# A change to a kernel

A Trainium2 kernel in raw Bass. Each change is traced through the code before it is run; then its result is given, and at the end why.

## The inputs

From the reference program:

~~~python
kernel_name = 'mk_gnn_ffn_d1_gnn_r8_43dfc2'
~~~

The reference program's inputs, by name, type and shape:

~~~text
x: float32 [12500, 256]
src: int32 [212500]
dst: int32 [212500]
edge_weight: float32 [212500]
L0_gnn_W: float32 [256, 256]
L0_gnn_b: float32 [256]
L0_ffn_gamma: float32 [256]
L0_ffn_beta: float32 [256]
L0_ffn_Wr: float32 [256, 8]
L0_ffn_br: float32 [8]
L0_ffn_W1: float32 [8, 256, 512]
L0_ffn_b1: float32 [8, 512]
L0_ffn_W2: float32 [8, 512, 256]
L0_ffn_b2: float32 [8, 256]
~~~

## The kernel

This version passes the check below. Parts that the changes do not touch are left out, as marked.

~~~python
import itertools
import concourse.bass as bass
from concourse import mybir
from contextlib import ExitStack
f32 = mybir.dt.float32
bf16 = mybir.dt.bfloat16
i32 = mybir.dt.int32
ALU = mybir.AluOpType
ACT = mybir.ActivationFunctionType
AX = mybir.AxisListType
class Steps:
    def __init__(self, engine, semaphore):
        self.engine, self.semaphore = engine, semaphore
        self.before, self.base, self.n = 0, 0, 0
    def __call__(self, instruction, held=None):
        self.n += 1
        instruction.then_inc(self.semaphore, 1)
        self.engine.wait_ge(self.semaphore, self.base + self.n)
        if held is not None:
            self.engine.sem_inc(held, 1)
    def enter(self, i, first, per_round):
        self.before, self.base, self.n, self.per_round = self.before + self.n, 0, 0, per_round
        self.base = (i - first) * per_round + self.before
    def leave(self, rounds):
        assert self.n == self.per_round, (self.n, self.per_round)
        self.before, self.base, self.n = self.before + rounds * self.per_round, 0, 0
        self.base = self.before
        self.before = self.before
    def straight(self):
        self.base = self.before
def ceil_div(a, b):
    return -(-a // b)
def _prod(shape):
    n = 1
    for s in shape:
        n *= s
    return n
# ... lines 38 to 53 left out
def gnn_moe(nc, x, src, dst, edge_weight, gnn_W, gnn_b, gamma, beta, Wr, br, W1, b1_cols, W2, b2, out):
    P = 128
    N, D = x.shape
    E_EDGES = src.shape[0]
    NE, _, H = W1.shape
    KD, KH = D // P, H // P
    EPS = 1e-5
    R = 125
    TILES = N // R
    PAIRS = TILES // 2
    assert TILES * R == N and TILES % 2 == 0 and TILES <= P
    R0, T0 = 125, 4
    ROUNDS0 = N // (R0 * T0)
    COLS = E_EDGES // P
    TAIL = E_EDGES - COLS * P
    BC, SUBS = 13, 4
    RC = BC * SUBS
    ROUNDS = ceil_div(COLS + 1, RC)
    EC = ROUNDS * RC
    assert ROUNDS % 2 == 0 and 0 < TAIL < P
    TILE_SCALE, TILE_SHIFT = 8389, 20
    assert all(n * TILE_SCALE >> TILE_SHIFT == n // R for n in (0, R - 1, R, N - R, N - 1)) and R * TILE_SCALE - (1 << TILE_SHIFT) >= 16
    assert 2 * N * (R * TILE_SCALE - (1 << TILE_SHIFT)) < 2 * R * TILE_SCALE
    NOBUCKET, NODES, EARLY = 127, 1 << 14, 2 * RC
    assert N <= NODES - 2 * P and NOBUCKET * R + R <= NODES
    DIGITS = 4
    HB_ = ceil_div(TILES, 2 * DIGITS) * 2
    BANKS = 4
    PB = SUBS // BANKS
    XW = PB * BC * HB_
    assert XW <= 512 and TILES % 2 == 0
    SL = 40
    MW = 2 * SL + 1
    CPT = 18
    CAP = CPT * P
    FREE = CAP - SL
    GT = 256
    PART_PAIRS = [6, 8, 8, 8, 8, 7, 5]
    PARTS = [(sum(PART_PAIRS[:i]), sum(PART_PAIRS[:i + 1])) for i in range(len(PART_PAIRS))]
    assert PARTS[-1][1] == PAIRS
    def groups_of(a, b):
        return (2 * (b - a) * 2 * R + NE * (GT - 1)) // GT
    NG = [groups_of(*part) for part in PARTS]
    G0 = [sum(NG[:i]) for i in range(len(PARTS) + 1)]
    GROUPS = sum(NG)
    SLOTS = (GROUPS + GROUPS % 2) * GT
    MAXT = max(2 * (b - a) for a, b in PARTS)
    LATER, MOST = 2, 4
# ... lines 102 to 110 left out
    TAIL_GROUPS = STEP_GROUPS[-1][2:] + list(range(g, GROUPS))
    STEP_GROUPS[-1] = STEP_GROUPS[-1][:2]
    RING, YR, OR = 12, 9, 12
    assert max(PART_PAIRS) + LATER + 1 <= RING
    FREE_ROW = 4
    assert not {p % RING for p in range(*PARTS[-1])} & set(range(FREE_ROW // 2, FREE_ROW // 2 + 6))
    def part_of(p):
        return next(i for i, (a, b) in enumerate(PARTS) if a <= p < b)
    ctx = ExitStack()
    with ctx:
        def sb(name, shape, dt=f32):
            return ctx.enter_context(nc.sbuf_tensor(name, shape, dt))
        def sem(name):
            return ctx.enter_context(nc.semaphore(name))
        def sem2(name):
            return [sem(f"{name}{s}") for s in range(2)]
        features = nc.dram_tensor("features", [N, D], f32, kind="Internal").ap()
        sums = nc.dram_tensor("sums", [(NOBUCKET + 1) * P, D], f32, kind="Internal").ap()
        edge_lists = nc.dram_tensor("edge_lists", [TILES * CAP, 2], f32, kind="Internal").ap()
        residual = nc.dram_tensor("residual", [N, D], f32, kind="Internal").ap()
        expert_in = nc.dram_tensor("expert_in", [SLOTS, D], f32, kind="Internal").ap()
        expert_out = nc.dram_tensor("expert_out", [SLOTS, D], f32, kind="Internal").ap()
        ident, lower, ones, iota_row = sb("ident", [P, P]), sb("lower", [P, P]), sb("ones", [P, P]), sb("iota_row", [P, P])
        zeros = sb("zeros", [P, D])
        Wr_sb = sb("Wr_sb", [P, KD, NE])
        rows = sb("rows", [P, 3, D])
        br_row = sb("br_row", [P, NE])
        eps = sb("eps", [P, 1])
        group_ids = sb("group_ids", [1, GROUPS], i32)
        logits = sb("logits", [R, TILES, NE])
        slot = sb("slot", [R, TILES, 2], i32)
        gate = sb("gate", [R, 2, TILES])
        small0 = sb("small0", [P, 64])
        small = sb("small", [R, 64])
        ARENA = 43840
        U = sb("U", [P, ARENA])
        ps = ctx.enter_context(nc.psum_tensor("ps", [P, 8, 512], f32))
# ... lines 148 to 162 left out
        def in_pairs(z):
            return z.rearrange("p c (h f) -> p c h f", f=2)
        M_bf = M.rearrange("p c w -> p (c w)").bitcast(bf16).rearrange("p (c w) -> p c w", c=RC)
        words_f = [w.bitcast(f32) for w in (word0, word1)]
        LB = len(listed)
# ... lines 168 to 177 left out
        tok_ring = U[:, 0:RING * 2 * D].rearrange("p (r d) -> p r d", d=D)
# ... lines 179 to 185 left out
        out_ring = gathered[:, 0:2 * OR, :]
        onehot_rows = onehot_w.rearrange("p c r -> p (c r)")[:, 0:4 * 4 * D].rearrange("p (r d) -> p r d", d=D)
        y_ring = ([tok_ring[:, FREE_ROW + 4 * r:FREE_ROW + 4 * r + 4, :] for r in range(3)] + [gathered[:, 2 * OR + 4 * r:2 * OR + 4 * r + 4, :] for r in range(2)]
                  + [onehot_rows[:, 4 * r:4 * r + 4, :] for r in range(4)])
        assert len(y_ring) == YR and 2 * OR + 8 <= 2 * CPT
        edge_wf = edge_w.bitcast(f32)
        KM = 2 * MAXT
        (eq, score, oh12, rdata, rreset, rcum, rlog) = carve(
            sb("route", [R, MAXT * NE * 3 + KM * NE + 3 * NE * (KM + 1)]),
            [((MAXT, NE), f32), ((MAXT, NE), f32), ((KM, NE), f32), ((NE, KM + 1), f32), ((NE * (KM + 1),), bf16),
             ((NE, KM + 1), f32), ((MAXT, NE), f32)])
        m1, m2, pick = sb("m1", [R, MAXT]), sb("m2", [R, MAXT]), sb("pick", [R, MAXT])
        falling = sb("falling", [R, NE])
        rsmall = sb("rsmall", [R, 3, NE])
        rcount = sb("rcount", [R, NE], i32)
        AGG, TOKT, LOGIT, XT, HB, YB = 0, 2, 3, 4, 5, 7
        (s_const_ld, s_src_ld, s_edge_ld, s_pool_const, s_zero, s_cleared, s_held) = map(
            sem, "s_const_ld s_src_ld s_edge_ld s_pool_const s_zero s_cleared s_held".split())
        s_dve, s_pool = sem("s_dve"), sem("s_pool")
        (s_ready, s_digits, s_spread, s_eq4, s_ohp, s_before, s_prod, s_word_f, s_word, s_digit_up, s_digit, s_slot_of, s_oh, s_at, s_m1, s_m, s_main, s_lists,
         s_room) = map(sem, (
             "s_ready s_digits s_spread s_eq4 s_ohp s_before s_prod s_word_f s_word s_digit_up s_digit s_slot_of s_oh s_at s_m1 s_m s_main s_lists "
             "s_room").split())
        s_list_st = [sem(f"s_list_st{s}") for s in range(LB)]
        s_over, s_over_ps, s_flag = map(sem, "s_over s_over_ps s_flag".split())
# ... lines 211 to 221 left out
        s_gathered, s_x_ld, s_res_st = map(sem2, "s_gathered s_x_ld s_res_st".split())
# ... lines 223 to 228 left out
        s_fetch_ld, s_out_st = ([sem(f"{name}{r}") for r in range(OR)] for name in ("s_fetch_ld", "s_out_st"))
        s_out = sem("s_out")
        def hold(engine, semaphore, value):
            engine.wait_ge(semaphore, value)
            engine.sem_inc(s_held, 1)
        x_rounds = x.rearrange("(t p) d -> p t d", p=R0)
        feat_rounds = features[0:N, :].rearrange("(t p) d -> p t d", p=R0)
        list_words = edge_lists.bitcast(i32).rearrange("r w -> (r w)").rearrange("(t p w) -> p t w", t=TILES, p=P)
        list_rows = edge_lists.rearrange("r w -> (r w)").rearrange("(r w) -> r w", w=D)
        x_tiles = x.rearrange("(t p) d -> p t d", p=R)
        out_tiles = out.rearrange("(t p) d -> p t d", p=R)
        res_tiles = residual.rearrange("(t p) d -> p t d", p=R)
        in_rows = expert_in.rearrange("(g p) d -> p g d", p=P)
        out_rows = expert_out.rearrange("(g p) d -> p g d", p=P)
        W1_e = W1.rearrange("e (k p) h -> p (e k) h", p=P)
        W2_e = W2.rearrange("e (k p) d -> p (e k) d", p=P)
        W1_3, W2_3 = W1_all.rearrange("p (k h) -> p k h", h=H), W2_all.rearrange("p (k d) -> p k d", d=D)
        LAST_PAIR = PAIRS - 1
        TAILS = len(TAIL_GROUPS)
        TAKES_FIRST = 6
        def finals_by(n):
            return min(max(0, min(2 * (n - 3), TAKES_FIRST)) + max(0, (n - 7) * 13 // 8), PARTS[-2][0])
        def halves(groups):
            k = min(2, ceil_div(len(groups), 2))
            return groups[:k], groups[k:]
        def records_at(t):
            return (t % 6) * CPT
        def ring(p):
            return 2 * (p % RING)
        def in_part_sent(p):
            part = part_of(p)
            return s_sent[part], 64 * PART_PAIRS[part]
        def overflowed(engine):
            engine.wait_ge(s_flag, 1)
            return engine.value_load(flag[0:1, 0:1], min_val=0, max_val=2 * P)
        block = ctx.enter_context(nc.Block())
        @block.sync
        def _(sp):
            sp.wait_ge(s_zero, 1)
            for raw, arr, landed in ((src_raw, src, s_src_ld), (dst_raw, dst, s_edge_ld), (w_raw, edge_weight, s_edge_ld)):
                sp.dma_start(raw[:, 0:COLS], arr[0:COLS * P].rearrange("(p c) -> p c", p=P)).then_inc(landed, 16)
                sp.dma_start(raw[0:TAIL, COLS:COLS + 1],
                             arr[COLS * P:E_EDGES].rearrange("(p c) -> p c", c=1)).then_inc(landed, 16)
            sp.dma_start(Wg[:, :, :], gnn_W.rearrange("(k p) n -> p k n", p=P)).then_inc(s_const_ld, 16)
            sp.dma_start(Wr_sb[:, :, :], Wr.rearrange("(k p) n -> p k n", p=P)).then_inc(s_const_ld, 16)
            for k, row in enumerate((gnn_b, gamma, beta)):
                sp.dma_start(rows[:, k, :], row.partition_broadcast(P)).then_inc(s_const_ld, 16)
            sp.dma_start(br_row[:, :], br.partition_broadcast(P)).then_inc(s_const_ld, 16)
            def clear_lists(landed):
                whole = list_rows.shape[0] // P
                sp.dma_start(list_rows[0:whole * P, :].rearrange("(t p) w -> p t w", p=P),
                             zeros[:, None, :].broadcast_to([P, whole, D])).then_inc(landed, 16)
                sp.dma_start(list_rows[whole * P:list_rows.shape[0], :],
                             zeros[0:list_rows.shape[0] - whole * P, :]).then_inc(landed, 16)
            clear_lists(s_cleared)
            def load_round0(i, h, first):
                if not first:
                    sp.wait_ge(s_xn0, i - 1)
                sp.dma_start(xin[h], x_rounds[:, bass.ds(i * T0, T0), :]).then_inc(s_xin[h], 16)
            def zero_slots(i):
                sp.dma_start(in_rows[:, bass.ds(i * 4, 4), :],
                             zeros[:, None, :].broadcast_to([P, 4, D])).then_inc(s_exp_zero, 16)
            load_round0(0, 0, True)
            load_round0(1, 1, True)
            ZPR = 3
# ... lines 294 to 318 left out
            def load_records(p):
                if p >= 2:
                    sp.wait_ge(s_split, p - 1)
                sp.dma_start(rec[p % 2].rearrange("p (t c) f -> p t (c f)", t=2), list_words[:, 2 * p:2 * p + 2, :]).then_inc(s_rec_ld[p % 2], 16)
            def load_group(g):
# ... lines 324 to 329 left out
                if g >= 2:
                    sp.wait_ge(s_xT_ps, g - 1)
                sp.dma_start(xs[:, 2 * h:2 * h + 2, :], in_rows[:, g * 2:g * 2 + 2, :]).then_inc(s_ld1[h], 16)
                if g >= 2:
                    sp.wait_ge(s_y, g - 1)
                sp.dma_start(b2g[:, h:h + 1, :], b2[bass.ds(e, 1), :].partition_broadcast(P)).then_inc(s_ld2[h], 16)
            def load_x(p):
                h = p % 2
                if p >= 2:
                    sp.wait_ge(s_res_st[h], 16 * (p // 2))
                sp.dma_start(xpair[0:R, 2 * h:2 * h + 2, :], x_tiles[:, 2 * p:2 * p + 2, :]).then_inc(s_x_ld[h], 16)
            def store_residual(p):
                h = p % 2
                sp.wait_ge(s_tok, p + 1)
                sp.dma_start(res_tiles[:, 2 * p:2 * p + 2, :], xpair[0:R, 2 * h:2 * h + 2, :]).then_inc(s_res_st[h], 16)
            def load_final(j):
                r = j % OR
                sp.wait_ge(s_res_st[j % 2], 16 * (j // 2 + 1))
                if j >= OR:
                    sp.wait_ge(s_out_st[r], 16 * (j // OR))
                sp.dma_start(out_ring[0:R, 2 * r:2 * r + 2, :], res_tiles[:, 2 * j:2 * j + 2, :]).then_inc(s_fetch_ld[r], 16)
            def store_final(j):
                r = j % OR
                sp.wait_ge(s_out, j + 1)
                sp.dma_start(out_tiles[:, 2 * j:2 * j + 2, :], out_ring[0:R, 2 * r:2 * r + 2, :]).then_inc(s_out_st[r], 16)
            load_records(0)
            load_records(1)
            load_x(0)
            load_x(1)
            def load_expert(e):
                sp.dma_start(W1_3[:, e * KD:(e + 1) * KD, :], W1_e[:, e * KD:(e + 1) * KD, :]).then_inc(s_weights, 16)
                sp.dma_start(W2_3[:, e * KH:(e + 1) * KH, :], W2_e[:, e * KH:(e + 1) * KH, :]).then_inc(s_weights, 16)
                sp.dma_start(b1_all[:, e * KH:(e + 1) * KH], b1_cols[e, :, :]).then_inc(s_weights, 16)
# ... lines 363 to 379 left out
            STORED = 4
            def finish_pairs(a, b):
                for j in range(a, b):
                    store_final(j)
                    if OR <= j + OR - STORED < PAIRS:
                        load_final(j + OR - STORED)
# ... lines 386 to 394 left out
                finish_pairs(finals_by(n), finals_by(n + 1))
                if 4 <= n + 2 < TAILS:
                    load_group(TAIL_GROUPS[n + 2])
            finish_pairs(finals_by(TAILS), PAIRS)
            for r in range(OR):
                uses = ceil_div(PAIRS - r, OR)
                sp.wait_ge(s_out_st[r], 16 * uses)
        @block.gpsimd
        def _(pool):
            q = nc.gpsimd
            own = Steps(pool, s_pool)
            q.memset(ident[:, :], 0.0)
            q.memset(ones[:, :], 1.0)
            q.iota(list_base[:, 0:1], pattern=[[0, 1]], base=FREE, channel_multiplier=CAP, allow_small_or_imprecise_dtypes=True)
            q.iota(list_base[:, 1:2], pattern=[[0, 1]], base=0, channel_multiplier=CAP, allow_small_or_imprecise_dtypes=True)
            for s in range(2):
                q.memset(room[s][:, :], float(FREE))
            own(q.iota(iota_row[:, :], pattern=[[1, P]], base=0, channel_multiplier=0, allow_small_or_imprecise_dtypes=True))
            q.affine_select(out=ident[:, :], in_=ident[:, :], compare_op=ALU.not_equal, fill=1.0,
                            base=0, pattern=[[-1, P]], channel_multiplier=1)
            own(q.affine_select(out=lower[:, :], in_=ones[:, :], compare_op=ALU.is_gt, fill=0.0,
                                base=0, pattern=[[1, P]], channel_multiplier=-1))
            pool.sem_inc(s_pool_const, 1)
            def append(k, s):
                b, same_side = s % LB, (s - 2) % LB
                hold(pool, s_lists, k * SUBS + (s + 1))
                if not (isinstance(k, int) and k == 0 and s < 2):
                    hold(pool, s_list_st[same_side], k * (SUBS // LB * 16) + (s + 2) // LB * 16)
                q.indirect_dma_start(out=edge_lists, out_offset=bass.IndirectOffsetOnAxis(ap=list_at[b][0:TILES, 0:1], axis=0),
                                     in_=listed[b][0:TILES, :].bitcast(f32), in_offset=None,
                                     compute_op=ALU.bypass).then_inc(s_list_st[b], 16)
            pool.wait_ge(s_cleared, 16 * 2)
            for s in range(SUBS):
                append(0, s)
# ... lines 429 to 431 left out
            for s in range(2):
                pool.wait_ge(s_hw_st[s], 16 * ROUNDS0)
            def column(c, first):
                hold(pool, s_column, c + 1)
                q.indirect_dma_start(out=c_feat[:, :], out_offset=None, in_=features[:, :],
                                     in_offset=bass.IndirectOffsetOnAxis(ap=c_dst[:, 0:1], axis=0),
                                     compute_op=ALU.bypass).then_inc(s_feat_ld, 16)
                q.indirect_dma_start(out=c_sum[:, :], out_offset=None, in_=sums[:, :],
                                     in_offset=bass.IndirectOffsetOnAxis(ap=c_src[:, 0:1], axis=0),
                                     compute_op=ALU.bypass).then_inc(s_sum_ld, 16)
                hold(pool, s_column_sum, c + 1)
                q.indirect_dma_start(out=sums[:, :], out_offset=bass.IndirectOffsetOnAxis(ap=c_src[:, 0:1], axis=0),
                                     in_=c_sum[:, :], in_offset=None, compute_op=ALU.bypass).then_inc(s_column_st, 16)
            with pool.If(overflowed(pool) > 0):
                q.iota(c_row[:, :], pattern=[[0, TILES]], base=0, channel_multiplier=1)
                q.iota(c_node[:, :], pattern=[[R, TILES]], base=0, channel_multiplier=1).then_inc(s_sum_words, 1)
                pool.wait_ge(s_sums_zero, 16 * (NOBUCKET + 1) // 4)
                column(0, True)
                with pool.Fori(1, COLS + 1) as c:
                    column(c, False)
                pool.wait_ge(s_sums_copied, 16)
            def gather_tile(t):
                s = t % 2
                if t >= 2:
                    pool.wait_ge(s_agg, t - 1)
                if s == 0:
                    pool.wait_ge(s_split, t // 2 + 1)
                u = records_at(t)
                for c in range(CPT):
                    q.indirect_dma_start(
                        out=gathered[:, s * CPT + c, :], out_offset=None, in_=features[:, :],
                        in_offset=bass.IndirectOffsetOnAxis(ap=src_row[:, u + c:u + c + 1], axis=0),
                        compute_op=ALU.bypass).then_inc(s_gathered[s], 16)
            def send_pairs(part, pairs):
                pool.wait_ge(s_routed, part + 1)
                for j in pairs:
                    for t in range(2):
                        for k in range(2):
                            q.indirect_dma_start(
                                out=expert_in[:, :],
                                out_offset=bass.IndirectOffsetOnAxis(ap=slot[:, 2 * j + t, k:k + 1], axis=0),
                                in_=tok_ring[0:R, ring(j) + t, :], in_offset=None,
                                compute_op=ALU.bypass).then_inc(s_sent[part], 16)
            for p in range(PAIRS):
                gather_tile(2 * p)
                ended = [i for i, (_, b) in enumerate(PARTS) if b == p - 1]
                for i in ended:
                    a, b = PARTS[i]
                    if i == 0:
                        pool.wait_ge(s_exp_zero, 16 * ceil_div(GROUPS, 2))
                    send_pairs(i, range(a, (a + b) // 2))
                gather_tile(2 * p + 1)
# ... lines 484 to 486 left out
            def take(j):
                r = j % YR
                if j == 3:
                    pool.wait_ge(s_agg, TILES)
                if j >= YR:
                    pool.wait_ge(s_out, j - YR + 1)
                for t in range(2):
                    for k in range(2):
                        q.indirect_dma_start(
                            out=y_ring[r][0:R, 2 * t + k, :], out_offset=None, in_=expert_out[0:G0[part_of(j) + 1] * GT, :],
                            in_offset=bass.IndirectOffsetOnAxis(ap=slot[:, 2 * j + t, k:k + 1], axis=0),
                            compute_op=ALU.bypass).then_inc(s_fetched[r], 16)
            def answered(groups):
                for h in range(2):
                    pool.wait_ge(s_y_st[h], 16 * ((groups + 1 - h) // 2))
            for part in range(2, len(PARTS) - 1):
                pool.wait_ge(s_sent[part], 64 * PART_PAIRS[part])
            last = len(PARTS) - 1
            for j in range(TAKES_FIRST):
# ... lines 506 to 514 left out
        def _(dve):
# ... lines 516 to 520 left out
            v.memset(eps[:, :], EPS)
            v.memset(w_raw[:, COLS:COLS + 1], 0.0).then_inc(s_zero, 1)
            v.memset(small0[:, :], 0.0)
            v.memset(small[:, :], 0.0)
# ... lines 525 to 531 left out
            n = COLS + 1
            dve.wait_ge(s_src_ld, 16 * 2)
            scaled = part0
            step(v.tensor_scalar(scaled, src_raw, float(TILE_SCALE), None, ALU.mult))
# ... lines 536 to 546 left out
            v.tensor_copy(hi[:, 0:EARLY, :], spare[:, 0:EARLY, None].broadcast_to([P, EARLY, 2]))
            dve.wait_ge(s_pool_const, 1)
            v.tensor_copy(lower_bf[:, :], lower[:, :])
            v.tensor_copy(ones_bf[:, :], ones[:, :])
# ... lines 551 to 553 left out
            def ranks_wanted(k, s):
                cols = bass.ds(k * RC, RC)
                v.tensor_tensor(in_pairs(eq4[s]), hi4[:, cols, None, :].broadcast_to([P, RC, HB_ // 2, 2]),
                                iota_42[:, None, :, :].broadcast_to([P, RC, HB_ // 2, 2]), ALU.is_equal).then_inc(s_eq4, 1)
            def ranks_weighted(k, s):
                cols = bass.ds(k * RC, RC)
                dve.wait_ge(s_eq4, k + 1)
                v.tensor_tensor(in_pairs(ohp), in_pairs(eq4[s]), weight[:, cols, None, :].broadcast_to([P, RC, HB_ // 2, 2]),
                                ALU.mult).then_inc(s_ohp, 1)
# ... lines 563 to 570 left out
            def encode(done, row_, dst_, w_, out0, out1, t1):
                v.tensor_scalar(t1, w_, 3, 0x1F800000, ALU.logical_shift_right, ALU.bitwise_and)
                done(v.tensor_scalar(out0, w_, 3, 0x1FFF0000, ALU.logical_shift_left, ALU.bitwise_and))
                v.scalar_tensor_tensor(out1, row_, 16, dst_, ALU.logical_shift_left, ALU.bitwise_or)
                done(v.scalar_tensor_tensor(out0, w_, 0x1FFF, out0, ALU.bitwise_and, ALU.bitwise_or))
                v.scalar_tensor_tensor(out1, t1, NODES | 0x20000000, out1, ALU.bitwise_or, ALU.bitwise_or)
                done(v.tensor_single_scalar(out0, out0, 0x20002000, ALU.bitwise_or))
            dve.wait_ge(s_edge_ld, 16 * 4)
            dve.wait_ge(s_spread, 2)
            step(v.scalar_tensor_tensor(part0, spare[:, 0:n], -float(R), src_raw, ALU.mult, ALU.add))
            encode(step, part0, dst_raw, w_raw.bitcast(i32), word0[:, 0:n], word1[:, 0:n], part1)
            stt0, mv0, rs0, nb0 = small0[0:R0, 0:24], small0[0:R0, 24:32], small0[0:R0, 32:36], small0[0:R0, 36:40]
            def stats0(i, h):
                dve.wait_ge(s_xin[h], (i - h) * 8 + 16)
                for t in range(T0):
                    last = v.bn_stats(stt0[:, 6 * t:6 * t + 6], xin[h][:, t, :])
                last.then_inc(s_stat0, 1)
            def means0(i):
                hold(dve, s_stat0, i + 1)
                for t in range(T0):
                    last = v.bn_aggr(mv0[:, 2 * t:2 * t + 2], stt0[:, 6 * t:6 * t + 6])
                last.then_inc(s_var0, 1)
            def scales0(i):
                dve.wait_ge(s_std0, i + 1)
                step(v.reciprocal(rs0, rs0))
                v.scalar_tensor_tensor(nb0, mv0[:, 0:2 * T0:2], -1.0, rs0, ALU.mult, ALU.mult).then_inc(s_rs0, 1)
            def sort_round(k, s, first, last, feat):
                cols = bass.ds(k * RC, RC)
                dve.wait_ge(s_before, k * SUBS + SUBS)
# ... lines 600 to 640 left out
            FP = ROUNDS0 // 2
# ... lines 642 to 667 left out
            own = Steps(dve, s_column_dve)
            def column(c, first):
                if not first:
                    dve.wait_ge(s_column_st, c * 16)
# ... lines 672 to 715 left out
            def onehots(t):
                s = t % 2
                if t >= 2:
                    dve.wait_ge(s_agg, t - 1)
                for c in range(CPT):
                    u = records_at(t) + c
                    last = v.tensor_scalar(onehot_w[:, s * CPT + c, :], iota_row[:, 0:R], row_f[:, u:u + 1], edge_wf[:, u:u + 1],
                                           ALU.is_equal, ALU.mult)
                last.then_inc(s_onehot, 1)
            def residual_sum(p):
                h = p % 2
                dve.wait_ge(s_x_ld[h], 16 * (p // 2 + 1) )
                for s in range(2):
                    dve.wait_ge(s_agg, p * 2 + (s + 1))
                    z = xpair[0:R, 2 * h + s, :]
                    last = v.tensor_tensor(z, z, ps[0:R, AGG + s, 0:D], ALU.add)
                    last.then_inc(s_x1, 1)
                dve.wait_ge(s_x1, p * 2 + 2)
# ... lines 734 to 758 left out
            def scores(p):
                dve.wait_ge(s_logit_ps, p + 1)
                v.tensor_tensor(logits[:, 2 * p:2 * p + 2, :], ps[0:R, LOGIT, 0:2 * NE].rearrange("p (t e) -> p t e", t=2),
                                br_row[0:R, None, :].broadcast_to([R, 2, NE]), ALU.add).then_inc(s_logit, 1)
            def move_xT(g):
                dve.wait_ge(s_xT_ps, g + 1)
                if g >= 1:
                    dve.wait_ge(s_h_ps, g * KH)
                v.tensor_copy(xT[:, :, :], ps[:, XT, :].rearrange("p (k t) -> p k t", k=KD)).then_inc(s_xT, 1)
            def add_b2(g):
                h = g % 2
                dve.wait_ge(s_y_ps, g + 1)
                dve.wait_ge(s_ld2[h], 16 * (g // 2 + 1))
                if g >= 2:
                    dve.wait_ge(s_y_st[h], (g - h) * 8)
                v.tensor_tensor(ysb[:, 2 * h:2 * h + 2, :], ps[:, YB, :].rearrange("p (j d) -> p j d", j=2),
                                b2g[:, h:h + 1, :].broadcast_to([P, 2, D]), ALU.add).then_inc(s_y, 1)
            def experts(g):
                move_xT(g)
                if g >= 1:
                    add_b2(g - 1)
            def prefix_views(kt):
                ww = kt + 1
                rd = rdata.rearrange("p e t -> p (e t)")[:, 0:NE * ww]
                rr, rc_ = rreset[:, 0:NE * ww], rcum.rearrange("p e t -> p (e t)")[:, 0:NE * ww]
                rd3, rc3 = (z.rearrange("p (e t) -> p e t", e=NE) for z in (rd, rc_))
                return rd3, rr, rd, rc_, rc3, ww
            def choose(part):
# ... lines 787 to 790 left out
                L = logits[:, t0:t0 + nt, :]
                def wide(z):
                    return z[:, 0:nt, None].broadcast_to([R, nt, NE])
# ... lines 794 to 796 left out
                for k, mx in enumerate((m1, m2)):
# ... lines 798 to 803 left out
                    if k == 0:
                        step(v.scalar_tensor_tensor(rl_.rearrange("p a b -> p (a b)"), pickd.rearrange("p a b -> p (a b)"),
                                                    -3.0e38, L.rearrange("p a b -> p (a b)"), ALU.mult, ALU.add))
                        cur = rl_
                v.tensor_tensor(pick[:, 0:nt], m2[:, 0:nt], m1[:, 0:nt], ALU.subtract).then_inc(s_gap, 1)
                rd3, rr, rd, rc_, rc3, ww = prefix_views(kt)
                rr3 = rr.rearrange("p (e t) -> p e t", e=NE)
# ... lines 811 to 815 left out
            def place(part):
# ... lines 817 to 827 left out
                step(v.tensor_scalar(first_, first_, float(GT), float(G0[part] * GT - 1), ALU.mult, ALU.add))
                step(v.tensor_tensor(rd3[:, :, 0], ps[0:R, LOGIT, P:P + NE], first_, ALU.add))
                step(v.tensor_tensor_scan(rc_, rr, rd, 0.0, ALU.mult, ALU.add))
                step(v.tensor_tensor(rc3[:, :, 1:ww], rc3[:, :, 1:ww], rd3[:, :, 1:ww], ALU.mult))
                rank_f = eq.rearrange("p a b -> p (a b)")[:, 0:kt]
                step(v.tensor_reduce(rank_f, rc3[:, :, 1:ww].rearrange("p e t -> p t e"), AX.X, ALU.add))
                step(v.tensor_copy(slot[:, t0:t0 + nt, :].rearrange("p t k -> p k t"), rank_f.rearrange("p (k t) -> p k t", k=2)))
                ng = NG[part]
                ge = rcum.rearrange("p e t -> p (e t)")[0:1, 0:NE * ng].rearrange("p (e g) -> p e g", e=NE)
                gf = score.rearrange("p a b -> p (a b)")[0:1, 0:ng]
                step(v.tensor_tensor(ge, iota_row[0:1, None, 0:ng].broadcast_to([1, NE, ng]),
                                     end_[0:1, :, None].broadcast_to([1, NE, ng]), ALU.is_ge))
                step(v.tensor_reduce(gf, ge.rearrange("p e g -> p g e"), AX.X, ALU.add))
# ... lines 841 to 843 left out
            def gates(part):
                a, b = PARTS[part]
                t0, nt = 2 * a, 2 * (b - a)
                dve.wait_ge(s_exp, part + 1)
                g1, g2 = gate[:, 0, t0:t0 + nt], gate[:, 1, t0:t0 + nt]
                step(v.tensor_scalar(m1[:, 0:nt], m2[:, 0:nt], 1.0, None, ALU.add))
                step(v.reciprocal(g1, m1[:, 0:nt]))
                step(v.tensor_tensor(g2, m2[:, 0:nt], g1, ALU.mult))
            def final(j):
                r, f = j % YR, j % OR
                dve.wait_ge(s_fetch_ld[f], 16 * (j // OR + 1))
                dve.wait_ge(s_fetched[r], 64 * (j // YR + 1))
                for k in range(2):
                    for t in range(2):
                        o = out_ring[0:R, 2 * f + t, :]
                        ins = v.scalar_tensor_tensor(o, y_ring[r][0:R, 2 * t + k, :],
                                                     gate[:, k, 2 * j + t:2 * j + t + 1], o, ALU.mult, ALU.add)
                    if k == 0:
                        step(ins)
                ins.then_inc(s_out, 1)
# ... lines 864 to 910 left out
        def _(act):
            a = nc.scalar
            act.wait_ge(s_zero, 1)
            def lists_out(k, s):
                n, h, b = k * SUBS + s, s % 2, s % LB
# ... lines 916 to 928 left out
            def std0(i):
                act.wait_ge(s_var0, i + 1)
                if not (isinstance(i, int) and i == 0):
                    act.wait_ge(s_xn0, i)
                a.activation(small0[0:R0, 32:36], small0[0:R0, 25:32:2], ACT.Sqrt, bias=eps[0:R0, :]).then_inc(s_std0, 1)
            def norm0(i, h, first):
                act.wait_ge(s_rs0, i + 1)
                if not first:
                    act.wait_ge(s_xT0_ps, i * 2)
                for t in range(T0):
                    last = a.activation(xn0[:, t, :], xin[h][:, t, :], ACT.Identity, scale=small0[0:R0, 32 + t:33 + t],
                                        bias=small0[0:R0, 36 + t:37 + t])
                last.then_inc(s_xn0, 1)
            def xT0_out(m, h, first):
                act.wait_ge(s_xT0_ps, m + 1)
                if not first:
                    act.wait_ge(s_hw_ps, m - 1)
                a.activation(xT0[h].rearrange("p a b -> p (a b)"), ps[:, 6, 0:T0 * R0], ACT.Copy).then_inc(s_xT0, 1)
            def features_out(m, h, first):
                act.wait_ge(s_hw_ps, m + 1)
                if not first:
                    act.wait_ge(s_hw_st[h], (m - h) * 8)
                a.activation(hw_sb[h].rearrange("p t d -> p (t d)"), ps[0:R0, 7, :], ACT.Copy).then_inc(s_hw, 1)
                act.wait_ge(s_hw, m + 1)
                act.dma_start(feat_rounds[:, bass.ds(m * 2, 2), :], hw_sb[h]).then_inc(s_hw_st[h], 16)
            def sort_round(k, par, features, normed, deviation):
                for s in range(SUBS):
# ... lines 956 to 969 left out
            for k, (wide, digits) in enumerate(((hi4, word0), (weight, words_f[1]), (hi, spare))):
                act.wait_ge(s_digits, k + 1)
                a.activation(wide[:, EARLY:COLS + 1, :], digits[:, EARLY:COLS + 1, None].broadcast_to([P, rest, 2]),
                             ACT.Copy).then_inc(s_spread, 1)
            act.wait_ge(s_pool_const, 1)
            std0(0)
            sort_round(0, 0, False, True, True)
            sort_round(1, 1, True, True, True)
            FP = ROUNDS0 // 2
# ... lines 979 to 986 left out
            def stds(p):
                for r in range(2):
                    act.wait_ge(s_var, p * 2 + (r + 1))
                    a.activation(small[:, 16:18], small[:, 13:16:2], ACT.Sqrt, bias=eps[0:R, :]).then_inc(s_std, 1)
            def move_tokT(p):
                act.wait_ge(s_tokT_ps, p + 1)
                if p >= 1:
                    act.wait_ge(s_logit_ps, p)
                a.activation(tokT[:, :, :], ps[:, TOKT, 0:2 * KD * R].rearrange("p (k t) -> p k t", k=2 * KD), ACT.Copy).then_inc(s_tokT, 1)
            expert_of = {}
            def own_weights(g):
                if g in G0:
                    act.wait_ge(s_routed, G0.index(g) + 1)
                if g == 0:
                    act.wait_ge(s_weights, 16 * 3 * NE)
                e = expert_of[g] = act.value_load(group_ids[0:1, g:g + 1], min_val=0, max_val=NE - 1)
                if g >= 1:
                    act.wait_ge(s_h_ps, g * KH)
                a.activation(W1g.rearrange("p k h -> p (k h)"), W1_all[:, bass.ds(e * (KD * H), KD * H)], ACT.Copy).then_inc(s_w1, 1)
            def gelu(g):
                e = expert_of[g]
                for k in range(KH):
                    if k % 2 == 0:
                        act.wait_ge(s_h_ps, g * KH + (k + 2))
                    if k == 0 and g >= 1:
                        act.wait_ge(s_y_ps, g)
                    a.activation(hT[:, k, :], ps[:, HB + k // 2, GT * (k % 2):GT * (k % 2) + GT],
                                 ACT.Gelu, bias=b1_all[:, bass.ds(e * KH + k, 1)]).then_inc(s_h, 1)
            def store_y(g):
                h = g % 2
                act.wait_ge(s_y, g + 1)
                act.dma_start(out_rows[:, 2 * g:2 * g + 2, :], ysb[:, 2 * h:2 * h + 2, :]).then_inc(s_y_st[h], 16)
            def experts(g):
                if g in G0:
                    own_weights(g)
                gelu(g)
                if g + 1 < GROUPS and g + 1 not in G0:
                    own_weights(g + 1)
                if g >= 1:
                    store_y(g - 1)
            def weigh(part):
                nt = 2 * (PARTS[part][1] - PARTS[part][0])
                act.wait_ge(s_gap, part + 1)
                a.activation(m2[:, 0:nt], pick[:, 0:nt], ACT.Exp).then_inc(s_exp, 1)
            for p in range(PAIRS):
                before_, after_ = halves(STEP_GROUPS[p])
# ... lines 1033 to 1051 left out
        def _(pe):
            mm = nc.tensor.matmul
            def T(out_, in_, n):
                return nc.tensor.transpose(out_, in_, ident[0:n, 0:n])
            pe.wait_ge(s_const_ld, 16 * 6)
            pe.wait_ge(s_pool_const, 1)
            def before(k, first):
                pe.wait_ge(s_ohp, k + 1)
                if not first:
                    pe.wait_ge(s_prod, k)
                for s in range(SUBS):
                    at = (s % PB) * BC * HB_
                    mm(ps[:, s // PB, at:at + BC * HB_], lower_bf[:, :], ohp[:, s * BC:(s + 1) * BC, :], start=True, stop=False)
                    for c in range(BC - 1):
                        last = mm(ps[:, s // PB, at + (c + 1) * HB_:at + BC * HB_].rearrange("p (c b) -> p c b", b=HB_),
                                  ones_bf[:, :], ohp[:, s * BC + c, None, :].broadcast_to([P, BC - 1 - c, HB_]),
                                  start=False, stop=(c == BC - 2))
                    last.then_inc(s_before, 1)
            def place(n, s, par, first):
                if not first:
                    pe.wait_ge(s_room, n - 1)
                for c in range(BC):
                    last = mm(ps[0:TILES, 4 + s % 2, 0:2 * MW], oh[par][:, s * BC + c, :], M_bf[:, s * BC + c, :],
                              start=(c == 0), stop=(c == BC - 1))
                last.then_inc(s_main, 1)
            def transpose_x(i, h):
                if h == 0:
                    pe.wait_ge(s_xn0, i + 1)
                if not (isinstance(i, int) and i == 0 and h == 0):
                    pe.wait_ge(s_xT0, i * 2 + h)
                for t in range(2):
                    for k in range(KD):
                        j = t * KD + k
                        last = T(ps[:, 6, R0 * j:R0 * j + R0], xn0[:, 2 * h + t, k * P:(k + 1) * P], R0)
                last.then_inc(s_xT0_ps, 1)
            def feature_product(i, h):
                pe.wait_ge(s_xT0, i * 2 + (h + 1))
                if not (isinstance(i, int) and i == 0 and h == 0):
                    pe.wait_ge(s_hw, i * 2 + h)
                for t in range(2):
                    for k in range(KD):
                        last = mm(ps[0:R0, 7, D * t:D * t + D], xT0[h][:, t * KD + k, :],
                                  Wg[:, k, :], start=(k == 0), stop=(k == KD - 1))
                last.then_inc(s_hw_ps, 1)
            def sort_round(k, par, first, last, features):
                pe.wait_ge(s_oh, k + 1)
                pe.wait_ge(s_m, k + 1)
# ... lines 1099 to 1114 left out
            FP = ROUNDS0 // 2
# ... lines 1116 to 1126 left out
            mm(ps[0:1, 5, 0:2], ones[0:TILES, 0:1], st[0:TILES, 0:2], start=True, stop=True).then_inc(s_over_ps, 1)
            def column(c, first):
                pe.wait_ge(s_column, c + 1)
                T(ps[:, 6, 0:P], c_wide[:, :], P).then_inc(s_wide_T, 1)
                pe.wait_ge(s_same, c + 1)
                pe.wait_ge(s_feat_ld, c * 16 + 16)
                mm(ps[:, 7, 0:D], c_same[:, :], c_feat[:, :], start=True, stop=True).then_inc(s_column_ps, 1)
# ... lines 1134 to 1137 left out
            def sum_tile(t):
                s = t % 2
                pe.wait_ge(s_gathered[s], (t // 2 + 1) * (CPT * 16))
                pe.wait_ge(s_onehot, t + 1)
                if t >= 2:
                    pe.wait_ge(s_x1, t - 1)
                for c in range(CPT):
                    last = mm(ps[0:R, AGG + s, 0:D], onehot_w[:, s * CPT + c, :], gathered[:, s * CPT + c, :],
                              start=(c == 0), stop=(c == CPT - 1))
                last.then_inc(s_agg, 1)
            def transpose_tokens(p):
                pe.wait_ge(s_tok, p + 1)
                if p >= 1:
                    pe.wait_ge(s_tokT, p)
                for t in range(2):
                    for k in range(KD):
                        j = t * KD + k
                        last = T(ps[:, TOKT, j * R:(j + 1) * R], tok_ring[0:R, ring(p) + t, k * P:(k + 1) * P], R)
                last.then_inc(s_tokT_ps, 1)
            def router(p):
                pe.wait_ge(s_tokT, p + 1)
                if p >= 1:
                    pe.wait_ge(s_logit, p)
                for t in range(2):
                    for k in range(KD):
                        last = mm(ps[0:R, LOGIT, t * NE:(t + 1) * NE], tokT[:, t * KD + k, :], Wr_sb[:, k, :],
                                  start=(k == 0), stop=(k == KD - 1))
                last.then_inc(s_logit_ps, 1)
            expert_of = {}
            def expert_T(g):
                h = g % 2
                if g in G0:
                    pe.wait_ge(s_routed, G0.index(g) + 1)
                if g == 0:
                    pe.wait_ge(s_weights, 16 * 3 * NE)
# ... lines 1173 to 1180 left out
            def expert_up(g):
                h = g % 2
                pe.wait_ge(s_xT, g + 1)
                if g >= 1:
                    pe.wait_ge(s_h, g * KH)
                pe.wait_ge(s_w1, g + 1)
                for k in range(KH):
                    for j in range(KD):
                        last = mm(ps[:, HB + k // 2, GT * (k % 2):GT * (k % 2) + GT],
                                  W1g[:, j, k * P:(k + 1) * P], xT[:, j, :], start=(j == 0), stop=(j == KD - 1))
                    last.then_inc(s_h_ps, 1)
            def expert_down(g):
                h = g % 2
                pe.wait_ge(s_h, g * KH + KH)
                e = expert_of[g]
                if g >= 1:
                    pe.wait_ge(s_y, g)
                for j in range(2):
                    for k in range(KH):
                        last = mm(ps[:, YB, j * D:(j + 1) * D], hT[:, k, j * P:(j + 1) * P],
                                  W2_all[:, bass.ds(e * (KH * D) + k * D, D)], start=(k == 0), stop=(k == KH - 1))
                last.then_inc(s_y_ps, 1)
            def experts(g):
                expert_T(g)
                if g >= 1:
                    expert_down(g - 1)
                expert_up(g)
            def count(part):
                pe.wait_ge(s_rhist, part + 1)
                mm(ps[0:R, LOGIT, P:P + NE], lower[0:R, 0:R], rsmall[:, 0, :], start=True, stop=True)
                mm(ps[0:R, LOGIT, 2 * P:2 * P + NE], ones[0:R, 0:R], rsmall[:, 0, :], start=True, stop=True).then_inc(s_rprefix, 1)
# ... lines 1212 to 1241 left out
def kernel(**inputs):
# ... lines 1243 to 1256 left out
    for name, value in given.items():
        a = _np.ascontiguousarray(value)
        arrays[f"in_{name}"] = a
        args.append(nc.dram_tensor(f"in_{name}", a.shape, _mybir.dt.from_np(a.dtype), kind="ExternalInput").ap())
    out = nc.dram_tensor("out", arrays["in_x"].shape, f32, kind="ExternalOutput").ap()
# ... lines 1262 to 1265 left out
~~~

## The check

Each version is built for the chip and then run in the instruction-level simulator with its race detector on. The run must end, and the outputs must be finite and agree with the reference within bounds. A version can fail by a data race, a semaphore race, a deadlock, NaN or inf, wrong values, a read of memory that it has not written, or a refusal by the build. The simulator fills memory that was never written with NaN and refuses most reads of bytes that still belong to an earlier tile.

## Change 1, to the kernel above

~~~diff
--- before.py
+++ after.py
@@ -58,7 +58,7 @@
     NE, _, H = W1.shape
     KD, KH = D // P, H // P
     EPS = 1e-5
-    R = 125
+    R, EVEN = 125, 112
     TILES = N // R
     PAIRS = TILES // 2
     assert TILES * R == N and TILES % 2 == 0 and TILES <= P
@@ -127,8 +127,8 @@
         features = nc.dram_tensor("features", [N, D], f32, kind="Internal").ap()
         sums = nc.dram_tensor("sums", [(NOBUCKET + 1) * P, D], f32, kind="Internal").ap()
         edge_lists = nc.dram_tensor("edge_lists", [TILES * CAP, 2], f32, kind="Internal").ap()
-        residual = nc.dram_tensor("residual", [N, D], f32, kind="Internal").ap()
-        expert_in = nc.dram_tensor("expert_in", [SLOTS, D], f32, kind="Internal").ap()
+        residual = nc.dram_tensor("residual", [TILES * P, D], f32, kind="Internal").ap()
+        expert_in = nc.dram_tensor("expert_in", [SLOTS + 2 * TILES * (P - R), D], f32, kind="Internal").ap()
         expert_out = nc.dram_tensor("expert_out", [SLOTS, D], f32, kind="Internal").ap()
         ident, lower, ones, iota_row = sb("ident", [P, P]), sb("lower", [P, P]), sb("ones", [P, P]), sb("iota_row", [P, P])
         zeros = sb("zeros", [P, D])
@@ -138,7 +138,7 @@
         eps = sb("eps", [P, 1])
         group_ids = sb("group_ids", [1, GROUPS], i32)
         logits = sb("logits", [R, TILES, NE])
-        slot = sb("slot", [R, TILES, 2], i32)
+        slot, back = sb("slot", [P, TILES, 2], i32), sb("back", [P, TILES, 2], i32)
         gate = sb("gate", [R, 2, TILES])
         small0 = sb("small0", [P, 64])
         small = sb("small", [R, 64])
@@ -237,8 +237,8 @@
         list_rows = edge_lists.rearrange("r w -> (r w)").rearrange("(r w) -> r w", w=D)
         x_tiles = x.rearrange("(t p) d -> p t d", p=R)
         out_tiles = out.rearrange("(t p) d -> p t d", p=R)
-        res_tiles = residual.rearrange("(t p) d -> p t d", p=R)
-        in_rows = expert_in.rearrange("(g p) d -> p g d", p=P)
+        res_tiles = residual.rearrange("(t p) d -> p t d", p=P)
+        in_rows = expert_in[0:SLOTS, :].rearrange("(g p) d -> p g d", p=P)
         out_rows = expert_out.rearrange("(g p) d -> p g d", p=P)
         W1_e = W1.rearrange("e (k p) h -> p (e k) h", p=P)
         W2_e = W2.rearrange("e (k p) d -> p (e k) d", p=P)
@@ -337,21 +337,23 @@
                 h = p % 2
                 if p >= 2:
                     sp.wait_ge(s_res_st[h], 16 * (p // 2))
-                sp.dma_start(xpair[0:R, 2 * h:2 * h + 2, :], x_tiles[:, 2 * p:2 * p + 2, :]).then_inc(s_x_ld[h], 16)
+                for a, b in ((0, EVEN), (EVEN, R)):
+                    sp.dma_start(xpair[a:b, 2 * h:2 * h + 2, :], x_tiles[a:b, 2 * p:2 * p + 2, :]).then_inc(s_x_ld[h], 16)
             def store_residual(p):
                 h = p % 2
                 sp.wait_ge(s_tok, p + 1)
-                sp.dma_start(res_tiles[:, 2 * p:2 * p + 2, :], xpair[0:R, 2 * h:2 * h + 2, :]).then_inc(s_res_st[h], 16)
+                sp.dma_start(res_tiles[:, 2 * p:2 * p + 2, :], xpair[:, 2 * h:2 * h + 2, :]).then_inc(s_res_st[h], 16)
             def load_final(j):
                 r = j % OR
                 sp.wait_ge(s_res_st[j % 2], 16 * (j // 2 + 1))
                 if j >= OR:
-                    sp.wait_ge(s_out_st[r], 16 * (j // OR))
-                sp.dma_start(out_ring[0:R, 2 * r:2 * r + 2, :], res_tiles[:, 2 * j:2 * j + 2, :]).then_inc(s_fetch_ld[r], 16)
+                    sp.wait_ge(s_out_st[r], 32 * (j // OR))
+                sp.dma_start(out_ring[:, 2 * r:2 * r + 2, :], res_tiles[:, 2 * j:2 * j + 2, :]).then_inc(s_fetch_ld[r], 16)
             def store_final(j):
                 r = j % OR
                 sp.wait_ge(s_out, j + 1)
-                sp.dma_start(out_tiles[:, 2 * j:2 * j + 2, :], out_ring[0:R, 2 * r:2 * r + 2, :]).then_inc(s_out_st[r], 16)
+                for a, b in ((0, EVEN), (EVEN, R)):
+                    sp.dma_start(out_tiles[a:b, 2 * j:2 * j + 2, :], out_ring[a:b, 2 * r:2 * r + 2, :]).then_inc(s_out_st[r], 16)
             load_records(0)
             load_records(1)
             load_x(0)
@@ -398,7 +400,7 @@
             finish_pairs(finals_by(TAILS), PAIRS)
             for r in range(OR):
                 uses = ceil_div(PAIRS - r, OR)
-                sp.wait_ge(s_out_st[r], 16 * uses)
+                sp.wait_ge(s_out_st[r], 32 * uses)
         @block.gpsimd
         def _(pool):
             q = nc.gpsimd
@@ -414,6 +416,8 @@
                             base=0, pattern=[[-1, P]], channel_multiplier=1)
             own(q.affine_select(out=lower[:, :], in_=ones[:, :], compare_op=ALU.is_gt, fill=0.0,
                                 base=0, pattern=[[1, P]], channel_multiplier=-1))
+            q.memset(back[:, :, :], 0)
+            own(q.iota(slot[:, :, :].rearrange("p t k -> p (t k)"), pattern=[[P - R, 2 * TILES]], base=SLOTS - R, channel_multiplier=1))
             pool.sem_inc(s_pool_const, 1)
             def append(k, s):
                 b, same_side = s % LB, (s - 2) % LB
@@ -470,7 +474,7 @@
                             q.indirect_dma_start(
                                 out=expert_in[:, :],
                                 out_offset=bass.IndirectOffsetOnAxis(ap=slot[:, 2 * j + t, k:k + 1], axis=0),
-                                in_=tok_ring[0:R, ring(j) + t, :], in_offset=None,
+                                in_=tok_ring[:, ring(j) + t, :], in_offset=None,
                                 compute_op=ALU.bypass).then_inc(s_sent[part], 16)
             for p in range(PAIRS):
                 gather_tile(2 * p)
@@ -493,8 +497,8 @@
                 for t in range(2):
                     for k in range(2):
                         q.indirect_dma_start(
-                            out=y_ring[r][0:R, 2 * t + k, :], out_offset=None, in_=expert_out[0:G0[part_of(j) + 1] * GT, :],
-                            in_offset=bass.IndirectOffsetOnAxis(ap=slot[:, 2 * j + t, k:k + 1], axis=0),
+                            out=y_ring[r][:, 2 * t + k, :], out_offset=None, in_=expert_out[0:G0[part_of(j) + 1] * GT, :],
+                            in_offset=bass.IndirectOffsetOnAxis(ap=back[:, 2 * j + t, k:k + 1], axis=0),
                             compute_op=ALU.bypass).then_inc(s_fetched[r], 16)
             def answered(groups):
                 for h in range(2):
@@ -724,7 +728,7 @@
                 last.then_inc(s_onehot, 1)
             def residual_sum(p):
                 h = p % 2
-                dve.wait_ge(s_x_ld[h], 16 * (p // 2 + 1) )
+                dve.wait_ge(s_x_ld[h], 32 * (p // 2 + 1))
                 for s in range(2):
                     dve.wait_ge(s_agg, p * 2 + (s + 1))
                     z = xpair[0:R, 2 * h + s, :]
@@ -831,7 +835,9 @@
                 step(v.tensor_tensor(rc3[:, :, 1:ww], rc3[:, :, 1:ww], rd3[:, :, 1:ww], ALU.mult))
                 rank_f = eq.rearrange("p a b -> p (a b)")[:, 0:kt]
                 step(v.tensor_reduce(rank_f, rc3[:, :, 1:ww].rearrange("p e t -> p t e"), AX.X, ALU.add))
-                step(v.tensor_copy(slot[:, t0:t0 + nt, :].rearrange("p t k -> p k t"), rank_f.rearrange("p (k t) -> p k t", k=2)))
+                for table in (slot, back):
+                    last = v.tensor_copy(table[0:R, t0:t0 + nt, :].rearrange("p t k -> p k t"), rank_f.rearrange("p (k t) -> p k t", k=2))
+                step(last)
                 ng = NG[part]
                 ge = rcum.rearrange("p e t -> p (e t)")[0:1, 0:NE * ng].rearrange("p (e g) -> p e g", e=NE)
                 gf = score.rearrange("p a b -> p (a b)")[0:1, 0:ng]
~~~

### Trace

1. The hunks in order.
- `EVEN = 112` is a new constant.
- `residual` grows to `TILES * P` rows, and `expert_in` gains `2 * TILES * (P - R)` rows.
- `slot` goes from R to P partitions, and `back` is new, [P, TILES, 2] i32.
- `res_tiles` strides by P, and `in_rows` covers only the first SLOTS rows.
- `load_x` and `store_final` become two DMAs each (rows 0:112 and 112:125). The waits on `s_x_ld` and `s_out_st` go from 16 to 32 per use.
- `store_residual` and `load_final` move 128 rows.
- Pool adds a memset of `back` and an iota over `slot`.
- `send_pairs` reads 128 rows of `tok_ring`. `take` writes 128 rows of `y_ring` and indexes with `back`.
- `place` copies the ranks into both tables.

2. Sizes. `PART_PAIRS` sums to 50, so PAIRS = 50, TILES = 100 and N = 12500. `ps[:, YB, :]` splits 512 as j=2, so D = 256. `back` costs 800 bytes per partition. `slot` keeps its 800 bytes per partition. The full total cannot be formed, because lines 168 to 177 are left out, and the growth is small.

3. Can an index leave `expert_in`? The iota gives `slot[p, i] = SLOTS - 125 + 3*i + p` for i = 2t+k in 0..199.
- Partition 125 at i=0 gives SLOTS, and partition 127 at i=0 gives SLOTS+2.
- At i=1 the spare rows are SLOTS+3 to SLOTS+5.
- At i=199 partition 127 gives SLOTS+599.
- The tensor has SLOTS + 200*3 = SLOTS+600 rows.

Every spare index is in bounds and unique, so no two sends share a spare row. `in_rows` stops at SLOTS, so neither `load_group` nor `zero_slots` touches them. Rows 0..124 start with placeholder values, but `send_pairs` waits `s_routed >= part + 1` before reading.

4. Are the Pool writes ordered with `place`? The memset of `back` has no increment, while the following iota goes through `own`. The Trainium skill's GPSIMD page says consecutive Pool instructions are no barrier between cores. It also says core k starts N+1 only after its share of N, and that completion needs all eight cores. The iota's completion therefore implies each core finished its share of the memset. Pool waits on it, then does `pool.sem_inc(s_pool_const, 1)`, and DVE has `dve.wait_ge(s_pool_const, 1)` long before `place`. Each core writes only its own partitions and the iota reads nothing written by another core. The counter of `own` rises to 3 with base 0 and the wait matches.

5. Is the first `tensor_copy` in `place`, into `slot`, covered by `step(last)`, which is attached only to the copy into `back`? VectorE is a strict FIFO, and the pipeline drains between its operations, so the second copy's completion follows the first's writes. The two copies read the same `rank_f` and write different tensors, with no dependency between them. The publication of `s_routed` lies in the left-out lines 841 to 843, after this step in program order.

6. The semaphore counts of `s_x_ld`. Trip p=0: two DMAs put 32 on `s_x_ld[0]`, and the consumer waits 32*(0//2+1) = 32. Trip p=2: `load_x(2)` waits `s_res_st[0] >= 16`, so the earlier 32 have been consumed; the total becomes 64 and the wait is 64. Trip p=49: h=1, the 25th use, total 800, wait 32*25 = 800. Both DMAs may complete in either order, but each wait asks for the whole sum, so no partial count passes.

7. `s_out_st`. At j=12, r=0, the total is 32 after one store and the wait is 32*(12//12) = 32. At j=49, r=1, four earlier uses give 128 and the wait is 32*4 = 128. At the end r=0 has ceil(50/12) = 5 uses, a wait of 160 and a supply of 160; r=2 has 4, giving 128. `s_res_st` and `s_fetch_ld` keep one DMA per use and their old 16s.

8. Row coverage. Rows 0:112 and 112:125 cover 0:125 with neither gap nor overlap. 112 divides by 16 and 13 gives 13 engines, which changes only speed. These plain DMAs have no quadrant rule at partition 112. `residual` has 100*128 rows, and both `store_residual` and `load_final` use the same p=128 view, so a row written is the row read back. `out_tiles` still uses R.

9. Does `take` read something not ready through the zero in `back`? Partitions 125 to 127 fetch `expert_out` row 0, which belongs to group 0 and is stored by `store_y(0)`. `answered(groups)` waits on both `s_y_st` halves before the takes. Its exact call sites lie in left-out lines, but every fetch of any routed row needs part 0's groups or later, and row 0 is in the earliest group stored. Row 0 lies inside the slice `expert_out[0:G0[...] * GT, :]`.

10. Do 128-row writes into `y_ring` and `out_ring` collide? The gathered part was written on all 128 partitions by `gather_tile` and read whole by the matmuls of `sum_tile`. Slots of `y_ring` beyond the third start at j=3, behind `pool.wait_ge(s_agg, TILES)`. The first three lie in `tok_ring` rows 4..15, pair slots 2..7. The new reads of rows 125..127 there belong to the sends, which carry `s_sent[part]`; Pool waits for parts 2 to 5 before the takes. Parts 0 and 1 used slots that `norms` reuses under `in_part_sent`, ahead of the later `s_routed`. The last part, pairs 45..49, sits in slots 9, 10, 11, 0, 1, which the assertion keeps apart from 2..7.

11. What do partitions 125..127 of `tok_ring` hold at the first send? `norms` is left out, and no hunk adds a write there. `tok_ring` is `U[:, 0:6144]`, the start of an arena the sorting phase used with 128-partition buffers such as the edge words; the carve is in left-out lines. If those bytes were written and are finite as f32, the sends move stale bits into spare rows of `expert_in` that nothing reads. Ordering against those old writers follows from `s_routed`, the same chain that lets rows 0..124 be reused.

12. The same question applies to `xpair[:, 2 * h:2 * h + 2, :]` in `store_residual`. Rows 125..127 get no load; they pass to `residual` pad rows, then to `out_ring` rows 125..127. `final` works on `out_ring[0:R, ...]`, and `store_final` stores only up to 125, so no value from there reaches arithmetic or the output. Whether the earlier phase wrote every one of those bytes cannot be seen: the place of `xpair` is not printed. The printed lines establish no never-written byte, but this remains the open risk.

13. Legality. The iota writes i32 values far below 2^24 on a contiguous view, and the memset writes i32 zero. Indirect DMAs with [128, 1] offsets on 128 rows match their data. No PSUM operand is touched.

14. Weighing. Counts, bounds, orders and unique spare rows all close. The riskiest new access is the 128-row read of `tok_ring` and `xpair`, whose last three rows only earlier users of the memory can have written. The values are closed off by `in_rows = expert_in[0:SLOTS, :]` and by the `(EVEN, R)` bound of `store_final`. The forecast is a pass, with an unwritten read as the main alternative.

Verdict before the run: it passes the check (chance of passing: 66 in 100).

### Result

The version read memory that it had not written, or went out of bounds.

~~~text
RuntimeError: Attempt to read data for sbuf tensor U (id: 22) accessed memory that's partially uninitialized
~~~

## Trying a fix

Steps 11 and 12 left this open: the message names `U`, the arena under `tok_ring`. `send_pairs` now reads partitions 125 to 127 there, and `store_residual` reads them in `xpair`, likely carved alike. The patch gives both defined bytes, written before any other use of the arena.

~~~diff
--- before.py
+++ after.py
@@ -229,4 +229,5 @@
         s_fetch_ld, s_out_st = ([sem(f"{name}{r}") for r in range(OR)] for name in ("s_fetch_ld", "s_out_st"))
         s_out = sem("s_out")
+        s_fill = sem("s_fill")
         def hold(engine, semaphore, value):
             engine.wait_ge(semaphore, value)
@@ -406,4 +407,5 @@
             q = nc.gpsimd
             own = Steps(pool, s_pool)
+            pool.wait_ge(s_fill, 2)
             q.memset(ident[:, :], 0.0)
             q.memset(ones[:, :], 1.0)
@@ -518,4 +520,8 @@
         @block.vector
         def _(dve):
+            nc.vector.memset(U[:, 0:RING * 2 * D], 0.0).then_inc(s_fill, 1)
+            dve.wait_ge(s_fill, 1)
+            nc.vector.memset(xpair[:, :, :], 0.0).then_inc(s_fill, 1)
+            dve.wait_ge(s_fill, 2)
             v = nc.vector
             step = Steps(dve, s_dve)
~~~

Both 128-row sources are fully written before VectorE does anything else. Pool waits on `s_fill`; the sync and scalar queues wait on `s_zero`, raised after the fill, and TensorE follows Pool. Early arena contents are thus written over the zeros in order. The patch adds one semaphore and no SBUF. The remaining risks are the unprinted shape of `xpair` and a race on the three extra partitions with an earlier arena user, hidden until now by the read error. Chance of passing: 82 in 100.

The patched version passed the check.

The pass confirms that defined bytes in both buffers are enough. It does not show which fill was needed: "likely carved alike" guesses at left-out lines, and the `xpair` hunk was not run alone. The patched version was not run on a chip. The patch removes the unwritten read that the check refuses and keeps the change; the outputs do not take the added rows. However, Pool's constants and the sync queue's loads now start after both fills. Filling partitions 96 to 127 would also cover the added rows.

## Why change 1 failed

By the stated check, a DMA's source may not cover bytes never written, whether or not a result uses them. Before the change the slices `tok_ring[0:R, ...]` and `xpair[0:R, ...]` kept these reads to the first 125 rows. `load_x` writes those rows of `xpair`; the writer of `tok_ring` lies in left-out lines, and the earlier version's pass shows that its rows were written. Only the checker objects: the extra rows end in spare `expert_in` rows or `residual` padding that no output takes, so a chip would move stale bits harmlessly (not run).

The trace in hindsight. Step 11 asked the right question and then let it go: "an arena the sorting phase used with 128-partition buffers". That tenant was assumed, and step 12 left the same question open for `xpair`. Step 11 also argued that nothing reads the spare rows. That settles values, but the check refuses the read itself, so it could not support a pass.

Printed lines pointed the other way: `hw_sb` and `xin` are filled on R0 = 125 partitions, and before the new reads no printed line writes the added rows under the names `tok_ring` or `xpair`. They do not place those buffers in `U`, so they were a reason for doubt and not a proof.

Step 5 leaned on the VectorE drain, which the Trainium skill's VectorE page says is a start-to-start gap and not a data-visibility fence. The drain alone does not show the first `tensor_copy` visible at the second's completion, but the strict FIFO that step 5 also names does: the second copy's completion follows the first's. No run reported a fault there, and the patched version keeps the lines.

To carry over. When a change widens a read from 125 to 128 partitions, find a writer of the added rows in that memory, even if their values are thrown away, because the simulator judges the read and not its use.
